# A change to a kernel

A Trainium2 kernel in raw Bass. Each change is traced through the code before it is run; then its result is given, and at the end why.

## The inputs

From the reference program:

~~~python
kernel_name = 'mk_perceiver_d1_seqx_r8_8704a6'
~~~

The reference program's inputs, by name, type and shape:

~~~text
x: float32 [1, 64, 256]
ctx_2048: float32 [1, 6272, 256]
L0_xattn_Wq: float32 [256, 256]
L0_xattn_Wk: float32 [256, 256]
L0_xattn_Wv: float32 [256, 256]
L0_attn_wq_codes: float32 [256, 2048]
L0_attn_wq_scales: float32 [8, 2048]
L0_attn_bq: float32 [2048]
L0_attn_wk_codes: float32 [256, 2048]
L0_attn_wk_scales: float32 [8, 2048]
L0_attn_bk: float32 [2048]
L0_attn_wv_codes: float32 [256, 2048]
L0_attn_wv_scales: float32 [8, 2048]
L0_attn_bv: float32 [2048]
L0_attn_wo_codes: float32 [2048, 256]
L0_attn_wo_scales: float32 [64, 256]
L0_attn_bo: float32 [256]
L0_ffn_gate_w: float32 [8, 256]
L0_ffn_gate_bias: float32 [8]
L0_ffn_shared_gw: float32 [704, 256]
L0_ffn_shared_dw: float32 [256, 352]
L0_ffn_up_w: float32 [8, 352, 256]
L0_ffn_down_w: float32 [8, 256, 176]
~~~

## The kernel

This version passes the check below. Parts that the changes do not touch are left out, as marked.

~~~python
from contextlib import ExitStack
import concourse.bass as bass
from concourse import mybir
F32 = mybir.dt.float32
F32R = mybir.dt.float32r
F16 = mybir.dt.float16
U32 = mybir.dt.uint32
ACT = mybir.ActivationFunctionType
ALU = mybir.AluOpType
AX_X = mybir.AxisListType.X
P = 128
N = 64
D = 256
DC = D // P
M = 6272
T = M // P
XH, XD = 32, 8
PAIRS = XH // 2
TERMS = 3
ROWS = TERMS * XD
RT = P // 2
PR = 2 * ROWS
KC = PAIRS * RT // P
VW = XD + 1
CT = 32
CG = P // CT
TRIO = 3
GROUPS = ((0, 0, TRIO), (TRIO * CG, TRIO, TRIO), (2 * TRIO * CG, 2 * TRIO, 2))
POS = XH // CG
HALF = N * XH // 2
SH, SD = 16, 128
HJ = SH // 2
HB = HJ // 2
FEAT = SH * SD
QB = 32
WS = 1024
RING = 2
NSL = DC * FEAT // WS
NB = D // QB
NQKV = 3 * NSL
UNITS = 4 * NSL
E, TOPK, H, HS = 8, 2, 176, 352
HC = H // 2
NR = E // 2 + 1
HID = NR * H
NK = -(-HID // P)
HR = HID - (NK - 1) * P
U = 8
PROJ, KV, TR, PV = 5, 4, 3, -1
FIRST, LAST = -(PROJ + 1), T - PV
HEAD = KV
LOOP0 = 1 - PV
ITERS = (T - PROJ - 1 - LOOP0) // U
LOOP1 = LOOP0 + ITERS * U
LAG = 7
LEAD, DEQ0, DEQ = 4, 0, 3
LN_EPS, RMS_EPS = 1e-5, 1e-6
class Tile:
    def __init__(self, i, c):
        self.i, self.c = i, c
    def ahead(self, k):
        return Tile(self.i, self.c + k)
    def exists(self):
        return self.i is not None or 0 <= self.c < T
    def slot(self, n):
        return self.c % n
    def count(self, per=1, plus=0):
        at = per * self.c + plus
        if self.i is None:
            return at if at > 0 else None
        return self.i * (U * per) + at
    def landed(self):
        n = (self.c // 4 + 1) * 16
        return n if self.i is None else self.i * (16 * U // 4) + n
def steps(engine, body, after):
    for c in range(FIRST, LOOP0):
        body(Tile(None, c))
        if c in after:
            after[c]()
    with engine.Fori(0, ITERS) as i:
        for j in range(U):
            body(Tile(i, LOOP0 + j))
    for c in range(LOOP1, LAST + 1):
        body(Tile(None, c))
def wait(engine, semaphore, count):
    if count is not None:
        engine.wait_ge(semaphore, count)
def perceiver(nc, x, ctx_t, xwq, xwkv, codes, scales, wo_scales, qkv_bias, bo, gate_w, gate_bias,
              up_w, down_w, eye, expert_ids, pair_heads, out):
    with ExitStack() as stack:
        def sb(name, shape, dt=F32):
            return stack.enter_context(nc.sbuf_tensor(name, shape, dt))
        def sem(name):
            return stack.enter_context(nc.semaphore(name))
        once = {}
        def ready(name):
            if name not in once:
                once[name] = sem(name)
            return once[name]
# ... lines 100 to 102 left out
        eps_rms = sb("eps_rms", [P, 1])
# ... lines 104 to 120 left out
        ctx_lo = sb("ctx_lo", [P, 2, DC, P], F32R)
        k_sq = sb("k_sq", [P, 2, D])
        k_ss = sb("k_ss", [P, 2, XH])
        k_ln = sb("k_ln", [P, 2, XH])
        k_r = sb("k_r", [P, 2, XH])
        k_n = sb("k_n", [P, 2, D])
        k12 = sb("k12", [P, 4, PAIRS, RT], F16)
        v_sb = sb("v_sb", [P, 8, XH, VW])
        kT = sb("kT", [P, 4, KC, P], F16)
        q_blk = sb("q_blk", [P, KC, 2, N], F16)
        blk_mask = sb("blk_mask", [P, 2])
        zeros = sb("zeros", [P, 512], F16)
        room = sb("room", [P, 4 * HALF])
        probs = room[:, 0:4 * HALF].rearrange("p (s h n) -> p s h n", s=2, h=2)
        hT = sb("hT", [P, DC, N])
        row_sum = sb("row_sum", [P, 1])
        spread = sb("spread", [P, P])
        bn = sb("bn", [P, 6])
        mv = sb("mv", [P, 2])
        mv_twin = sb("mv_twin", [P, 2])
        var = sb("var", [P, 4])
        root = sb("root", [P, 1])
        rs = sb("rs", [P, 1])
        q_f = sb("q_f", [N, D])
        q_sq = sb("q_sq", [N, D])
        q_ss = sb("q_ss", [N, 3, XH])
        q_n = sb("q_n", [N, D])
        q_room = sb("q_room", [N, PAIRS, RT], F16)
        o_sb = sb("o_sb", [P, POS, N])
        o_den = sb("o_den", [P, XH // DC])
        o_cat = sb("o_cat", [P, XH // DC, XD])
        x1 = sb("x1", [P, P])
        x1b = sb("x1b", [P, P])
        x2 = sb("x2", [P, P])
        qk_sb = room[:, 0:FEAT].rearrange("p (w s n) -> p w s n", w=2, s=2)
        v_tok = room[:, FEAT:FEAT + 1024]
        pT = room[:, 3072:3584].rearrange("p (i m) -> p i m", m=P)
        s_p = room[:, 3584:4096].rearrange("p (i b k) -> p i b k", b=2, k=N)
# ... lines 159 to 174 left out
        g_we = sb("g_we", [P, E // 2])
        sig, act_g = (room[:, k * HID:(k + 1) * HID].rearrange("p (r n) -> p r n", n=H) for k in range(2))
        hid = room[:, 2 * HID:3 * HID]
        heT = room[:, 3 * HID:3 * HID + NK * P].rearrange("p (i m) -> p i m", m=P)
        ps = stack.enter_context(nc.psum_tensor("ps", [P, 8, 512], F32))
        ps_scores = [ps[:, 0:2, :], ps[:, 2:4, :]]
        ps_kv = [ps[:, 4, :], ps[:, 5, :]]
        ps_o = [ps[:, 6, 0:2 * TRIO * N], ps[:, 7, 0:2 * N]]
        ps_oT = ps[:, 0, 0:XH // DC * VW].rearrange("p (r v) -> p r v", v=VW)
        ps_qk = [[ps[:, 0, :], ps[:, 2, :]], [ps[:, 1, :], ps[:, 3, :]]]
        ps_qkT = [[ps[:, 6, :], ps[:, 0, :]], [ps[:, 7, :], ps[:, 1, :]]]
        ps_v = [ps[:, 4, :], ps[:, 5, :]]
        ps_s = [ps[:, 2 + s, 0:2 * P] for s in range(2)]
        ps_pT = [ps[:, 6 + s, 0:2 * P] for s in range(2)]
        ps_oTh = [[ps[:, 2 * s + b, 0:HB * N].rearrange("p (j n) -> p j n", n=N) for b in range(2)] for s in range(2)]
        ps_turned = ps[:, 5, 0:P]
        ps_wo, ps_down, ps_gate = ps[:, 7, 0:P], ps[:, 6, 0:P], ps[:, 7, 0:E]
        ps_hT = [ps[:, bank, 0:P] for bank in (5, 7, 0, 1)]
        ctx_in = [sem(f"ctx_in{k}") for k in range(4)]
        ctx_hi_done, ctx_lo_done = sem("ctx_hi_done"), sem("ctx_lo_done")
        kv_mm, sq_done, ss_done = sem("kv_mm"), sem("sq_done"), sem("ss_done")
        ln_done, r_done, kn_done = sem("ln_done"), sem("r_done"), sem("kn_done")
        k1_done, k2_done, v_done = sem("k1_done"), sem("k2_done"), sem("v_done")
        keys_in = [sem(f"keys_in{k}") for k in range(4)]
        scores_mm, exp_done, pv_done = sem("scores_mm"), sem("exp_done"), sem("pv_done")
        codes_in = [sem(f"codes_in{k}") for k in range(RING)]
        scales_in = [sem(f"scales_in{k}") for k in range(RING)]
        ring_free = [sem(f"ring_free{k}") for k in range(RING)]
        qk_mm, v_mm, q_out, k_out, v_out = sem("qk_mm"), sem("v_mm"), sem("q_out"), sem("k_out"), sem("v_out")
        att_qT, att_kT, biased = sem("att_qT"), sem("att_kT"), sem("biased")
        att_mm, att_max, att_shifted = sem("att_mm"), sem("att_max"), sem("att_shifted")
        att_exp, att_sum, att_inv, att_p = sem("att_exp"), sem("att_sum"), sem("att_inv"), sem("att_p")
        pT_mm, pT_out, oT_mm, oT_out = sem("pT_mm"), sem("pT_out"), sem("oT_mm"), sem("oT_out")
        up_mm, sig_done, gs_done, hid_done, hT_mm, hT_out = (
            sem("up_mm"), sem("sig_done"), sem("gs_done"), sem("hid_done"), sem("hT_mm"), sem("hT_out"))
        q_parts = q_room[:, :, 0:PR].rearrange("p r (h a d) -> p r h a d", h=2, a=TERMS)
        def kv_bank(tile):
            if tile.i is None and tile.c in (2, 3):
                return ps[:, 9 - tile.c, :]
            return ps_kv[tile.slot(2)]
        def key_parts(tile):
            return k12[:, tile.slot(4), :, 0:PR].rearrange("p r (h a d) -> p r h a d", h=2, a=TERMS)
        def key_part(tile, a):
            return key_parts(tile)[:, :, :, a, :]
        block = stack.enter_context(nc.Block())
        @block.sync
        def _(sp):
            sp.dma_start(x_sb[:], x).then_inc(ready("x_in"), 16)
            sp.dma_start(wkv_f[:, 1], xwkv[:, 1]).then_inc(ready("wkv_in1"), 16)
            def load(t):
                if t >= 4:
                    sp.wait_ge(ctx_hi_done, t - 3)
                    sp.wait_ge(ctx_lo_done, t - 3)
                sp.dma_start(ctx_f[:, t % 4], ctx_t[t]).then_inc(ctx_in[t % 4], 16)
            def turn(t):
                sp.wait_ge(k2_done, t + 1)
                if t >= 4:
                    sp.wait_ge(scores_mm, 2 * t - 6)
                rows = k12[:, t % 4].rearrange("p r w -> p (r w)")
                sp.dma_start_transpose(kT[:, t % 4], rows).then_inc(keys_in[t % 4], 16)
            def load_codes(u):
                sp.dma_start(w_all[:, u], codes[:, u]).then_inc(codes_in[u % RING], 16)
            def load_scales(u):
                sp.wait_ge(ring_free[u % RING], u // RING + 1)
                if u < NQKV:
                    sp.dma_start(s_ring[:, u % RING, 0:512], scales[u].unsqueeze(1).to_broadcast(
                        [NB, P // NB, 512])).then_inc(scales_in[u % RING], 16)
                else:
                    sp.dma_start(s_ring[:, u % RING], wo_scales[u - NQKV].unsqueeze(0).to_broadcast(
                        [QB, P // QB, WS])).then_inc(scales_in[u % RING], 16)
            def load_experts():
                for r in range(NR):
                    sp.dma_start(up_sb[:, :, r], up_w[:, :, r]).then_inc(ready("up_in"), 16)
                sp.dma_start(dn_sb[:], down_w).then_inc(ready("down_in"), 16)
# ... lines 249 to 271 left out
        def _(pool):
            def norm_scale(name):
                pool.wait_ge(ready(name + "_var"), 6)
                nc.gpsimd.tensor_tensor(rs[:], var[:, 3:4], root[:], ALU.pow).then_inc(ready(name + "_scale"), 1)
            pool.memset(zeros[:], 0.0).then_inc(ready("zeros"), 1)
            pool.memset(q_room[:, :, PR:RT], 0.0).then_inc(ready("pads"), 1)
            pool.memset(k12[:, :, :, PR:RT], 0.0).then_inc(ready("pads"), 1)
            pool.memset(v_sb[:, :, :, XD], 1.0).then_inc(ready("v_ones"), 1)
            for k in range(RING):
                pool.memset(s_ring[0:1, k, 0:1], 0.0).then_inc(ring_free[k], 1)
            pool.memset(root[:], -0.5)
            pool.memset(minus[:], -1.0 / D).then_inc(ready("minus"), 1)
            pool.wait_ge(ready("eye_in"), 16)
            nc.gpsimd.tensor_tensor(twins[:], ident[:, 0:N].unsqueeze(1).to_broadcast([P, DC, N]),
                                    ident[:, N:P].unsqueeze(1).to_broadcast([P, DC, N]), ALU.add).then_inc(
                ready("twins"), 1)
            nc.gpsimd.tensor_copy(ident16[:], ident[:]).then_inc(ready("ident16"), 1)
            def dequantise(u):
                pool.wait_ge(codes_in[u % RING], (u // RING + 1) * 16)
                pool.wait_ge(scales_in[u % RING], (u // RING + 1) * 16)
                if u < NQKV:
                    w = w_all[:, u].rearrange("p (c n) -> p c n", c=DC)
                    s = s_ring[:, u % RING, 0:512].unsqueeze(1).to_broadcast([P, DC, 512])
                else:
                    w, s = w_all[:, u], s_ring[:, u % RING]
                nc.gpsimd.tensor_tensor(w, w, s, ALU.mult).then_inc(ring_free[u % RING], 1)
            def second_part(keys):
                wait(pool, k1_done, keys.count(plus=1))
                nc.gpsimd.tensor_tensor(
                    key_part(keys, 2),
                    k_n[:, keys.slot(2)].rearrange("p (r h d) -> p r h d", h=2, d=XD),
                    key_part(keys, 0), ALU.subtract).then_inc(k2_done, 1)
            for c in range(FIRST, LAST + 1):
                t = Tile(None, c)
                split, keys = t.ahead(PROJ + 1), t.ahead(TR)
                if keys.exists() and c < 0:
                    second_part(keys)
                if split.exists():
                    wait(pool, ctx_hi_done, split.count(plus=1))
                    nc.gpsimd.tensor_tensor(ctx_lo[:, split.slot(2)], ctx_f[:, split.slot(4)],
                                            ctx_hi[:, split.slot(2)].bitcast(F32),
                                            ALU.subtract).then_inc(ctx_lo_done, 1)
                if keys.exists() and c >= 0:
                    second_part(keys)
                u, piece = divmod(c - DEQ0, DEQ)
                if 0 <= u < UNITS and piece == 0:
                    dequantise(u)
                if split.c == 0:
                    norm_scale("ln1")
            norm_scale("ln2")
            norm_scale("ln3")
        def twin_statistics(act, name):
            act.wait_ge(ready(name + "_stats"), 2)
            nc.scalar.activation(mv_twin[N:P], mv[0:N], ACT.Copy).then_inc(ready(name + "_var"), 1)
        @block.scalar
        def _(act):
# ... lines 328 to 331 left out
            def rounded_weights(c):
                act.wait_ge(ready(f"wkv_in{c}"), 16)
                nc.scalar.activation(wkv_hi[:, c], wkv_f[:, c], ACT.Copy).then_inc(ready(f"wkv_hi{c}"), 1)
            def rounded_context(t):
                act.wait_ge(ctx_in[t], 16)
                nc.scalar.activation(ctx_hi[:, t], ctx_f[:, t], ACT.Copy).then_inc(ctx_hi_done, 1)
# ... lines 338 to 343 left out
            def queries_copied():
                act.wait_ge(ready("q_mm"), 1)
                act.wait_ge(ready("ln1_scale"), 1)
                nc.scalar.activation(q_f[:], ps[0:N, 0, 0:D], ACT.Copy, scale=rs[0:N]).then_inc(
                    ready("q_copied"), 1)
                act.wait_ge(ready("q_copied"), 1)
                nc.scalar.activation(q_sq[:], q_f[:], ACT.Square).then_inc(ready("q_sq"), 1)
            def queries_rms():
                act.wait_ge(ready("q_ss"), 1)
                nc.scalar.activation(q_ss[:, 1], q_ss[:, 0], ACT.Ln, bias=eps_rms[0:N],
                                     scale=1.0 / XD).then_inc(ready("q_ln"), 1)
                act.wait_ge(ready("q_ln"), 1)
                nc.scalar.activation(q_ss[:, 2], q_ss[:, 1], ACT.Exp, scale=-0.5).then_inc(ready("q_r"), 1)
            def exps(t, half):
                wait(act, scores_mm, t.count(2, half + 1))
                wait(act, pv_done, t.count(2, half - 3))
                nc.scalar.activation(probs[:, t.slot(2), half], ps_scores[half].rearrange("p b n -> p (b n)"),
                                     ACT.Exp).then_inc(exp_done, 1)
            def step(t):
                if t.exists():
                    exps(t, 0)
                r = t.ahead(KV)
                if r.exists():
                    a = r.slot(2)
                    wait(act, kv_mm, r.count(plus=1))
                    wait(act, ss_done, r.count(plus=-1))
                    nc.scalar.activation(k_sq[:, a], kv_bank(r)[:, 0:D], ACT.Square).then_inc(sq_done, 1)
                if r.i is None and r.c == 1:
                    queries_rms()
                if r.i is None and 0 <= r.c < HEAD:
                    nc.scalar.activation(v_sb[:, r.slot(8), :, 0:XD], kv_bank(r)[:, D:2 * D].rearrange(
                        "p (h d) -> p h d", d=XD), ACT.Copy).then_inc(v_done, 1)
                if t.exists():
                    exps(t, 1)
                if r.exists():
                    wait(act, ss_done, r.count(plus=1))
                    nc.scalar.activation(k_ln[:, a], k_ss[:, a], ACT.Ln, bias=eps_rms[:],
                                         scale=1.0 / XD).then_inc(ln_done, 1)
                    wait(act, ln_done, r.count(plus=1))
                    wait(act, kn_done, r.count(plus=-1))
                    nc.scalar.activation(k_r[:, a], k_ln[:, a], ACT.Exp, scale=-0.5).then_inc(r_done, 1)
            steps(act, step, {-4: queries_copied})
            act.wait_ge(pv_done, 2 * T)
            nc.scalar.activation(o_sb[:, 2 * TRIO:POS].rearrange("p a n -> p (a n)"), ps_o[1], ACT.Copy).then_inc(
                ready("o_pairs"), 1)
            twin_statistics(act, "ln2")
            act.wait_ge(ready("ln2_scale"), 1)
            for s in range(2):
                act.wait_ge(qk_mm, 2 * s + 1)
                nc.scalar.activation(qk_sb[:, 0, s], ps_qk[0][s], ACT.Copy, scale=rs[:]).then_inc(q_out, 1)
                act.wait_ge(qk_mm, 2 * s + 2)
                nc.scalar.activation(qk_sb[:, 1, s], ps_qk[1][s], ACT.Copy, scale=rs[:]).then_inc(k_out, 1)
            for s in range(2):
                pairs = slice(2 * s, 2 * s + 2)
                act.wait_ge(att_shifted, s + 1)
                nc.scalar.activation(s_p[:, pairs], s_p[:, pairs], ACT.Exp, scale=float(SD) ** -0.5).then_inc(att_exp, 1)
                act.wait_ge(v_mm, s + 1)
                nc.scalar.activation(v_tok[:, s * 512:(s + 1) * 512], ps_v[s], ACT.Copy, scale=rs[:]).then_inc(
                    v_out, 1)
                act.wait_ge(pT_mm, s + 1)
                nc.scalar.activation(pT[:, pairs], ps_pT[s].rearrange("p (i m) -> p i m", m=P),
                                     ACT.Copy).then_inc(pT_out, 1)
            nc.scalar.preload_act_table(ACT.Sigmoid)
            twin_statistics(act, "ln3")
            act.wait_ge(ready("gate_mm"), 1)
            act.wait_ge(ready("ln3_scale"), 1)
            nc.scalar.activation(g_sc[:], ps_gate, ACT.Sigmoid, scale=rs[:]).then_inc(ready("gate_scores"), 1)
            def hidden_out(i):
                act.wait_ge(hT_mm, i + 1)
                rows = P if i < NK - 1 else HR
                nc.scalar.activation(heT[0:rows, i], ps_hT[i % 4][0:rows], ACT.Copy).then_inc(hT_out, 1)
            for r in range(NR):
                act.wait_ge(up_mm, r + 1)
                nc.scalar.activation(sig[:, r], ps[:, r, 0:H], ACT.Sigmoid, scale=rs[:]).then_inc(sig_done, 1)
            for i in range(NK):
                hidden_out(i)
        def layernorm_dve(dve, name, src):
# ... lines 421 to 424 left out
            nc.vector.tensor_scalar(spread[:], twins[:].rearrange("p c n -> p (c n)"), row_sum[:], None,
                                    ALU.mult).then_inc(ready(name + "_spread"), 1)
            st = ready(name + "_stats")
            nc.vector.bn_stats(bn[:], src).then_inc(st, 1)
# ... lines 429 to 432 left out
        def variance_dve(dve, name):
# ... lines 434 to 436 left out
            dve.wait_ge(v, 2)
            nc.vector.tensor_scalar(var[:, 0:1], mv[:, 0:1], mv_twin[:, 0:1], 0.5, ALU.subtract, ALU.mult).then_inc(v, 1)
            nc.vector.tensor_scalar(var[:, 1:2], mv[:, 1:2], mv_twin[:, 1:2], 0.5, ALU.add, ALU.mult).then_inc(v, 1)
            dve.wait_ge(v, 4)
            nc.vector.scalar_tensor_tensor(var[:, 2:3], var[:, 0:1], var[:, 0:1], var[:, 1:2], ALU.mult,
                                           ALU.add).then_inc(v, 1)
            dve.wait_ge(v, 5)
            nc.vector.tensor_scalar(var[:, 3:4], var[:, 2:3], LN_EPS, None, ALU.add).then_inc(v, 1)
        @block.vector
        def _(dve):
            nc.vector.memset(eps_rms[:], RMS_EPS).then_inc(ready("eps_set"), 1)
            dve.wait_ge(ready("x_in"), 16)
            layernorm_dve(dve, "ln1", x_sb[:])
# ... lines 450 to 456 left out
            qp = q_n[:].rearrange("p (r h d) -> p r h d", h=2, d=XD)
            def queries_squared():
                dve.wait_ge(ready("q_sq"), 1)
                nc.vector.tensor_reduce(q_ss[:, 0], q_sq[:].rearrange("p (h d) -> p h d", d=XD), AX_X,
                                        ALU.add).then_inc(ready("q_ss"), 1)
            def queries_split():
                dve.wait_ge(ready("q_r"), 1)
                nc.vector.scalar_tensor_tensor(
                    qn, q_f[:].rearrange("p (h d) -> p h d", d=XD), float(XD) ** -0.5,
                    q_ss[:, 2].unsqueeze(2).to_broadcast([N, XH, XD]), ALU.mult, ALU.mult).then_inc(
                    ready("q_n"), 1)
                dve.wait_ge(ready("q_n"), 1)
                for a in (0, 2):
                    nc.vector.tensor_copy(q_parts[:, :, :, a, :], qp).then_inc(ready("q_parts"), 1)
                dve.wait_ge(ready("q_parts"), 2)
                nc.vector.tensor_tensor(q_parts[:, :, :, 1, :], qp, q_parts[:, :, :, 0, :],
                                        ALU.subtract).then_inc(ready("q_parts"), 1)
            def queries_placed():
                dve.wait_ge(ready("qT_mm"), 1)
                dve.wait_ge(ready("mask_in"), 16)
                q_t = ps[:, 1, :].bitcast(F16)[:, 0:KC * N].rearrange("p (c n) -> p c n", c=KC)
                for s in range(2):
                    nc.vector.tensor_scalar(q_blk[:, :, s], q_t, blk_mask[:, s:s + 1], None,
                                            ALU.mult).then_inc(ready("q_blk"), 1)
            def split_context(t):
                split = t.ahead(PROJ + 1)
                if split.i is None and split.c < 2:
                    return
                if split.exists():
                    a = split.slot(4)
                    n = (split.c // 4 + 1) * 16
                    dve.wait_ge(ctx_in[a], n if split.i is None else split.i * (16 * U // 4) + n)
                    if split.i is None and split.c == 2:
                        dve.wait_ge(ctx_hi_done, 2)
                    wait(dve, kv_mm, split.count(plus=-1))
                    nc.vector.tensor_copy(ctx_hi[:, split.slot(2)], ctx_f[:, a]).then_inc(ctx_hi_done, 1)
            def keys_summed(r):
                wait(dve, sq_done, r.count(plus=1))
                wait(dve, ln_done, r.count(plus=-1))
                nc.vector.tensor_reduce(k_ss[:, r.slot(2)], k_sq[:, r.slot(2)].rearrange(
                    "p (h d) -> p h d", d=XD), AX_X, ALU.add).then_inc(ss_done, 1)
            def values_copied(r):
                wait(dve, kv_mm, r.count(plus=1))
                wait(dve, pv_done, r.count(2, -10))
                if r.i is None and r.c == HEAD:
                    dve.wait_ge(v_done, HEAD)
                nc.vector.tensor_copy(
                    v_sb[:, r.slot(8), :, 0:XD],
                    kv_bank(r)[:, D:2 * D].rearrange("p (h d) -> p h d", d=XD)).then_inc(v_done, 1)
            def keys_scaled(r):
                kn = k_n[:, r.slot(2)].rearrange("p (h d) -> p h d", d=XD)
                wait(dve, r_done, r.count(plus=1))
                wait(dve, k2_done, r.count(plus=-1))
                nc.vector.tensor_tensor(
                    kn, kv_bank(r)[:, 0:D].rearrange("p (h d) -> p h d", d=XD),
                    k_r[:, r.slot(2)].unsqueeze(2).to_broadcast([P, XH, XD]), ALU.mult).then_inc(kn_done, 1)
                wait(dve, kn_done, r.count(plus=1))
                back = r.ahead(-4)
                if back.exists():
                    dve.wait_ge(keys_in[back.slot(4)], back.landed())
                pairs = k_n[:, r.slot(2)].rearrange("p (r h d) -> p r h d", h=2, d=XD)
                nc.vector.tensor_copy(key_parts(r)[:, :, :, 0:2, :], pairs.unsqueeze(3).to_broadcast(
                    [P, PAIRS, 2, 2, XD])).then_inc(k1_done, 1)
            def step(t):
                r = t.ahead(KV)
                if r.i is None and r.c < HEAD:
                    if r.exists():
                        keys_summed(r)
                    split_context(t)
                    if r.c == 1:
                        queries_split()
                    if r.exists():
                        keys_scaled(r)
                else:
                    split_context(t)
                    if r.exists():
                        keys_summed(r)
                        values_copied(r)
                        keys_scaled(r)
            steps(dve, step, {-4: queries_squared, -3: queries_placed})
            dve.wait_ge(pv_done, 2 * T - 1)
            nc.vector.tensor_copy(o_sb[:, 0:2 * TRIO].rearrange("p a n -> p (a n)"), ps_o[0]).then_inc(
                ready("o_trios"), 1)
            dve.wait_ge(ready("oT_cross"), 1)
            nc.vector.reciprocal(o_den[:], ps_oT[:, :, XD]).then_inc(ready("o_den"), 1)
            dve.wait_ge(ready("o_den"), 1)
            nc.vector.tensor_tensor(o_cat[:], ps_oT[:, :, 0:XD],
                                    o_den[:].unsqueeze(2).to_broadcast([P, XH // DC, XD]), ALU.mult).then_inc(
                ready("o_cat"), 1)
            dve.wait_ge(ready("o_cat"), 1)
            nc.vector.scalar_tensor_tensor(x1[:], x_sb[:], 1.0, o_cat[:].rearrange("p h d -> p (h d)"), ALU.mult, ALU.add,
                                           accum_out=row_sum[:]).then_inc(ready("x1"), 1)
            dve.wait_ge(ready("x1"), 1)
# ... lines 550 to 553 left out
            def turned(w, s, turned_mm):
                dve.wait_ge(turned_mm, s + 1)
                heads = slice(s * HB, (s + 1) * HB)
                nc.vector.tensor_tensor(
                    qkT[:, w, heads], ps_qkT[w][s].rearrange("p (j b n) -> p j b n", j=HB, b=2),
                    bias_t[:, w].rearrange("p (b j) -> p j b", b=2)[:, heads].unsqueeze(3).to_broadcast([SD, HB, 2, N]),
                    ALU.add).then_inc(biased, 1)
            def shifted(s):
                sc = ps_s[s].rearrange("p (i b k) -> p i b k", i=2, b=2)
                pairs = slice(2 * s, 2 * s + 2)
                dve.wait_ge(att_mm, s + 1)
                nc.vector.tensor_reduce(s_max[:, pairs], sc, AX_X, ALU.max).then_inc(att_max, 1)
                dve.wait_ge(att_max, s + 1)
                nc.vector.tensor_tensor(s_p[:, pairs], sc, s_max[:, pairs].unsqueeze(3).to_broadcast([P, 2, 2, N]),
                                        ALU.subtract).then_inc(att_shifted, 1)
            def normalised(s):
                pairs = slice(2 * s, 2 * s + 2)
                dve.wait_ge(att_exp, s + 1)
                nc.vector.tensor_reduce(s_sum[:, pairs], s_p[:, pairs], AX_X, ALU.add).then_inc(att_sum, 1)
                dve.wait_ge(att_sum, s + 1)
                nc.vector.reciprocal(s_inv[:, pairs], s_sum[:, pairs]).then_inc(att_inv, 1)
                dve.wait_ge(att_inv, s + 1)
                nc.vector.tensor_tensor(s_p[:, pairs], s_p[:, pairs], s_inv[:, pairs].unsqueeze(3).to_broadcast(
                    [P, 2, 2, N]), ALU.mult).then_inc(att_p, 1)
            def values_out(s):
                heads = slice(s * HB, (s + 1) * HB)
                dve.wait_ge(oT_mm, s + 1)
                for b in range(2):
                    nc.vector.tensor_tensor(
                        oT[:, b, heads], ps_oTh[s][b],
                        bias_t[:, 2, b * HJ + s * HB:b * HJ + (s + 1) * HB].unsqueeze(2).to_broadcast([SD, HB, N]),
                        ALU.add).then_inc(oT_out, 1)
# ... lines 586 to 596 left out
            dve.wait_ge(ready("x1b"), 1)
            nc.vector.scalar_tensor_tensor(x2[:], ps_wo, 1.0, x1b[:], ALU.mult, ALU.add, accum_out=row_sum[:]).then_inc(
                ready("x2"), 1)
            dve.wait_ge(ready("x2"), 1)
# ... lines 601 to 604 left out
            def link(i):
                route[0] += 1
                i.then_inc(r, 1)
                dve.wait_ge(r, route[0])
# ... lines 609 to 618 left out
            for a in range(2):
                nc.vector.tensor_scalar(g_we[a * N:(a + 1) * N], g_w[a * N:(a + 1) * N, a * E // 2:(a + 1) * E // 2],
                                        g_sum[a * N:(a + 1) * N, 1:2], rs[a * N:(a + 1) * N], ALU.mult,
                                        ALU.mult).then_inc(ready("weights"), 1)
            for r in range(NR):
                gate, up = ps[:, r, 0:H], ps[:, r, H:2 * H]
                scale = rs[:] if r == 0 else g_we[:, r - 1:r]
                dve.wait_ge(sig_done, r + 1)
                nc.vector.scalar_tensor_tensor(act_g[:, r], gate, rs[:], sig[:, r], ALU.mult,
                                               ALU.mult).then_inc(gs_done, 1)
                dve.wait_ge(gs_done, r + 1)
                if r == 1:
                    dve.wait_ge(ready("weights"), 2)
                nc.vector.scalar_tensor_tensor(hid[:, r * H:(r + 1) * H], up, scale, act_g[:, r], ALU.mult,
                                               ALU.mult).then_inc(hid_done, 1)
            dve.wait_ge(ready("down_mm"), 1)
            nc.vector.tensor_tensor(x1[:], ps_down, x2[:], ALU.add).then_inc(ready("y"), 1)
        @block.tensor
        def _(pe):
            def turn_centred(name, src, given):
                pe.wait_ge(given, 1)
                nc.tensor.matmul(ps_turned, src, ident[:], start=True, stop=False)
                pe.wait_ge(ready(name + "_spread"), 1)
                pe.wait_ge(ready("minus"), 1)
                nc.tensor.matmul(ps_turned, minus[:], spread[:], start=False, stop=True).then_inc(
                    ready(name + "_hT_mm"), 1)
            def keep_busy(n):
                for _ in range(n):
                    nc.tensor.matmul(ps[:, 3, :], zeros[:, 0:P], zeros[:], start=True, stop=True, skip_group_check=True)
            def contract(dst, rhs, **flags):
                for c in range(DC):
                    last = nc.tensor.matmul(dst, hT[:, c, :], rhs(c), start=(c == 0), stop=(c == DC - 1))
                return last
# ... lines 652 to 657 left out
            def queries_mm():
                pe.wait_ge(ready("wq_in"), 16)
                pe.wait_ge(ready("ln1_hT"), 1)
                contract(ps[0:N, 0, 0:D], lambda c: wq_sb[:, c, :]).then_inc(ready("q_mm"), 1)
            def queries_turned():
                pe.wait_ge(ready("q_parts"), 3)
                pe.wait_ge(ready("ident16"), 1)
                pe.wait_ge(ready("pads"), 2)
                flat = q_room[:].rearrange("p r w -> p (r w)")
                for c in range(KC):
                    last = nc.tensor.transpose(ps[:, 1, :].bitcast(F16)[:, c * N:(c + 1) * N],
                                               flat[:, c * P:(c + 1) * P], ident16[0:N, 0:N])
                last.then_inc(ready("qT_mm"), 1)
            def scores(t, half):
                if half == 0:
                    if t.i is None and t.c == 0:
                        pe.wait_ge(ready("q_blk"), 2)
                        pe.wait_ge(ready("v_ones"), 1)
                    pe.wait_ge(keys_in[t.slot(4)], t.landed())
                wait(pe, exp_done, t.count(2, half - 1))
                for k in range(PAIRS // 2):
                    r = half * PAIRS // 2 + k
                    e, at = k % 2, k // 2 * P
                    rows = slice(e * RT, e * RT + PR)
                    last = nc.tensor.matmul(ps_scores[half][:, e, at:at + P], kT[rows, t.slot(4), r // 2],
                                            q_blk[rows, r // 2].rearrange("p h n -> p (h n)"), start=(k < 2),
                                            stop=(k >= PAIRS // 2 - 2), skip_group_check=True)
                last.then_inc(scores_mm, 1)
            def values(t, group):
                if group == 0 and t.i is None and t.c == 0:
                    pe.wait_ge(v_done, HEAD)
                    pe.wait_ge(kn_done, HEAD)
                    for sums in ps_o:
                        nc.tensor.matmul(sums, zeros[:, 0:P], zeros[:, 0:sums.shape[1]], start=True, stop=True,
                                         skip_group_check=True)
                first, at, heads = GROUPS[group]
                if group < 2:
                    wait(pe, exp_done, t.count(2, group + 1))
                if group == 0:
                    wait(pe, v_done, t.count(plus=1))
                at = at % (2 * TRIO) * N
                moving = probs[:, t.slot(2)].rearrange("p h n -> p (h n)")
                for j in range(CG):
                    slot = first + heads * j
                    last = nc.tensor.matmul(ps_o[group // 2][CT * j:CT * j + heads * VW, at:at + heads * N],
                                            v_sb[:, t.slot(8), slot:slot + heads].rearrange("p h v -> p (h v)"),
                                            moving[:, slot * N:(slot + heads) * N], start=False, stop=False,
                                            skip_group_check=True)
                if group > 0:
                    last.then_inc(pv_done, 1)
            def project_context(kv):
                wait(pe, ctx_hi_done, kv.count(plus=1))
                if kv.i is not None or kv.c >= 6:
                    wait(pe, v_done, kv.count(plus=-1))
                    wait(pe, kn_done, kv.count(plus=-1))
                elif kv.c >= 4:
                    pe.wait_ge(v_done, kv.c - 3)
                    pe.wait_ge(kn_done, kv.c - 3)
                a, dst = kv.slot(2), kv_bank(kv)
                for c in range(DC):
                    if kv.i is None and kv.c == 0:
                        pe.wait_ge(ready(f"wkv_hi{c}"), 1)
                    nc.tensor.matmul(dst, ctx_hi[:, a, c], wkv_hi[:, c], start=(c == 0), stop=False)
                    if kv.i is None and kv.c == 0:
                        pe.wait_ge(ready(f"wkv_lo{c}"), 1)
                    nc.tensor.matmul(dst, ctx_hi[:, a, c], wkv_lo[:, c], start=False, stop=False)
                wait(pe, ctx_lo_done, kv.count(plus=1))
                for c in range(DC):
                    last = nc.tensor.matmul(dst, ctx_lo[:, a, c], wkv_hi[:, c], start=False, stop=(c == DC - 1))
                last.then_inc(kv_mm, 1)
            def step(t):
                pv, kv = t.ahead(PV), t.ahead(PROJ)
                for half in range(2):
                    if t.exists():
                        scores(t, half)
                for group in range(len(GROUPS)):
                    if pv.exists():
                        values(pv, group)
                if t.i is None and t.c == 0:
                    project_context(kv.ahead(-1))
                if kv.exists() and not (t.i is None and t.c == -1):
                    project_context(kv)
            steps(pe, step, {-5: queries_mm, -2: queries_turned})
            pe.wait_ge(ready("o_trios"), 1)
            pick = ident[:].rearrange("p (j v) -> p j v", v=CT)
            for at in range(POS):
                if at == 2 * TRIO:
                    pe.wait_ge(ready("o_pairs"), 1)
                own = at % TRIO * VW
                c, k = divmod(at, CG)
                last = nc.tensor.matmul(ps_oT[c * N:(c + 1) * N, k * CG:(k + 1) * CG], o_sb[:, at],
                                        pick[:, :, own:own + VW], start=True, stop=True, skip_group_check=True)
# ... lines 750 to 755 left out
            def project(dst, w, s):
                for c in range(DC):
                    for b in range(2):
                        last = nc.tensor.matmul(dst[b * N:(b + 1) * N], hT[:, c, :],
                                                w_all[:, 3 * (2 * b + s) + w, c * 512:(c + 1) * 512],
                                                start=(c == 0), stop=(c == DC - 1), skip_group_check=True)
                return last
            def turn_heads(w, s, copied, done):
                pe.wait_ge(copied, s + 1)
                for j in range(HB):
                    last = nc.tensor.transpose(ps_qkT[w][s][:, j * P:(j + 1) * P],
                                               qk_sb[:, w, s, j * SD:(j + 1) * SD], ident[:])
                last.then_inc(done, 1)
            def attend(s):
                pe.wait_ge(biased, 2 * s + 2)
                for j in range(s * HB, (s + 1) * HB):
                    a, i = j % 2, j // 2 % 2
                    for b in range(2):
                        at = (2 * i + b) * N
                        last = nc.tensor.matmul(ps_s[s][a * N:(a + 1) * N, at:at + N], qkT[:, 0, j, b],
                                                qkT[:, 1, j, b], start=True, stop=True, skip_group_check=True)
                last.then_inc(att_mm, 1)
            def turn_probs(s):
                pe.wait_ge(att_p, s + 1)
                for i in range(2):
                    last = nc.tensor.transpose(ps_pT[s][:, i * P:(i + 1) * P],
                                               s_p[:, 2 * s + i].rearrange("p b k -> p (b k)"), ident[:])
                last.then_inc(pT_mm, 1)
            def weigh(s):
                pe.wait_ge(v_out, s + 1)
                pe.wait_ge(pT_out, s + 1)
                for j in range(s * HB, (s + 1) * HB):
                    a, i = j % 2, j // 2
                    for b in range(2):
                        last = nc.tensor.matmul(ps_oTh[s][b][:, j % HB], v_tok[b * N:(b + 1) * N, j * SD:(j + 1) * SD],
                                                pT[b * N:(b + 1) * N, i, a * N:(a + 1) * N], start=True, stop=True,
                                                skip_group_check=True)
                last.then_inc(oT_mm, 1)
            wo = w_all[:, NQKV:].rearrange("p s (h n) -> p (s h) n", n=D)
            def join_heads(s):
                pe.wait_ge(oT_out, 2 * s + 2)
                for j in range(s * HB, (s + 1) * HB):
                    for b in range(2):
                        for c in range(DC):
                            last = nc.tensor.matmul(ps_wo[c * N:(c + 1) * N], oT[:, b, j],
                                                    wo[:, b * HJ + j, c * P:(c + 1) * P], start=(j == 0 and b == 0),
                                                    stop=(j == HJ - 1 and b == 1), skip_group_check=True)
                return last
# ... lines 804 to 833 left out
            def go_up(r):
                for c in range(DC):
                    for a in range(2):
                        last = nc.tensor.matmul(ps[a * N:(a + 1) * N, r, 0:2 * H], hT[:, c, :], up_sb[:, c, r, a],
                                                start=(c == 0), stop=(c == DC - 1), skip_group_check=True)
                last.then_inc(up_mm, 1)
            def turn_hidden(i):
                cols = hid[:, i * P:min(HID, (i + 1) * P)]
                pe.wait_ge(hid_done, (min(HID, (i + 1) * P) - 1) // H + 1)
                if i >= 4:
                    pe.wait_ge(hT_out, i - 3)
                nc.tensor.transpose(ps_hT[i % 4][0:cols.shape[1]], cols, ident[:]).then_inc(hT_mm, 1)
            def go_down(i):
                rows = P if i < NK - 1 else HR
                pe.wait_ge(hT_out, i + 1)
                for a in range(2):
                    for c in range(DC):
                        last = nc.tensor.matmul(ps_down[c * N:(c + 1) * N], heT[0:rows, i, a * N:(a + 1) * N],
                                                dn_sb[0:rows, i, a, c * P:(c + 1) * P], start=(i == 0 and a == 0),
                                                stop=(i == NK - 1 and a == 1), skip_group_check=True)
                return last
# ... lines 855 to 870 left out
def kernel(x, ctx_2048, L0_xattn_Wq, L0_xattn_Wk, L0_xattn_Wv, L0_attn_wq_codes, L0_attn_wq_scales,
# ... lines 872 to 878 left out
    def rows(w):
        w = np.asarray(w)
        return w.reshape(NB, DC, P // NB, w.shape[1]).transpose(0, 2, 1, 3).reshape(P, DC, w.shape[1])
    def halves(a):
        a = np.asarray(a)
        return a.reshape(-1, NB, DC, P // NB).transpose(0, 2, 1, 3).reshape(a.shape)
# ... lines 885 to 887 left out
    pairs = [half * PAIRS // 2 + k % 2 * (PAIRS // 4) + k // 2 for half in range(2) for k in range(PAIRS // 2)]
# ... lines 889 to 893 left out
    def v_cols(w):
        w = np.asarray(w)
        return w.reshape(-1, SH, P // QB, QB).transpose(0, 1, 3, 2).reshape(w.shape)
# ... lines 897 to 913 left out
    arrays = {
# ... lines 915 to 930 left out
        "expert_ids": np.tile(np.arange(E, dtype=np.float32), (P, 1)),
# ... lines 932 to 935 left out
    args = [nc.dram_tensor(n, a.shape, mybir.dt.from_np(a.dtype), kind="ExternalInput").ap()
            for n, a in arrays.items()]
    out = nc.dram_tensor("out", (P, P), F32, kind="ExternalOutput").ap()
# ... lines 939 to 943 left out
~~~

## The check

Each version is built for the chip and then run in the instruction-level simulator with its race detector on. The run must end, and the outputs must be finite and agree with the reference within bounds. A version can fail by a data race, a semaphore race, a deadlock, NaN or inf, wrong values, a read of memory that it has not written, or a refusal by the build. The simulator fills memory that was never written with NaN and refuses most reads of bytes that still belong to an earlier tile.

## Change 1, to the kernel above

~~~diff
--- before.py
+++ after.py
@@ -46,15 +46,18 @@
 NK = -(-HID // P)
 HR = HID - (NK - 1) * P
 U = 8
-PROJ, KV, TR, PV = 5, 4, 3, -1
-FIRST, LAST = -(PROJ + 1), T - PV
-HEAD = KV
-LOOP0 = 1 - PV
-ITERS = (T - PROJ - 1 - LOOP0) // U
+PROJ, KV, TR, PV = 5, 5, 4, -1
+FIRST, LAST = -(PROJ + 2), T - PV
+HEAD = 4
+LOOP0 = 4
+PAIR0, PAIR1 = 3, T - PROJ - 2
+ITERS = (T - PROJ - 2 - LOOP0) // U
 LOOP1 = LOOP0 + ITERS * U
 LAG = 7
 LEAD, DEQ0, DEQ = 4, 0, 3
 LN_EPS, RMS_EPS = 1e-5, 1e-6
+def singly(t):
+    return t.i is None and (t.c < PAIR0 or t.c > PAIR1)
 class Tile:
     def __init__(self, i, c):
         self.i, self.c = i, c
@@ -64,6 +67,10 @@
         return self.i is not None or 0 <= self.c < T
     def slot(self, n):
         return self.c % n
+    def odd(self):
+        return self.c % 2 == 1
+    def probs_slot(self):
+        return 0 if self.odd() else 1 + self.c // 2 % 2
     def count(self, per=1, plus=0):
         at = per * self.c + plus
         if self.i is None:
@@ -130,8 +137,8 @@
         q_blk = sb("q_blk", [P, KC, 2, N], F16)
         blk_mask = sb("blk_mask", [P, 2])
         zeros = sb("zeros", [P, 512], F16)
-        room = sb("room", [P, 4 * HALF])
-        probs = room[:, 0:4 * HALF].rearrange("p (s h n) -> p s h n", s=2, h=2)
+        room = sb("room", [P, 6 * HALF])
+        probs = room[:].rearrange("p (s h n) -> p s h n", s=3, h=2)
         hT = sb("hT", [P, DC, N])
         row_sum = sb("row_sum", [P, 1])
         spread = sb("spread", [P, P])
@@ -194,7 +201,7 @@
         ctx_hi_done, ctx_lo_done = sem("ctx_hi_done"), sem("ctx_lo_done")
         kv_mm, sq_done, ss_done = sem("kv_mm"), sem("sq_done"), sem("ss_done")
         ln_done, r_done, kn_done = sem("ln_done"), sem("r_done"), sem("kn_done")
-        k1_done, k2_done, v_done = sem("k1_done"), sem("k2_done"), sem("v_done")
+        k2_done, v_done = sem("k2_done"), sem("v_done")
         keys_in = [sem(f"keys_in{k}") for k in range(4)]
         scores_mm, exp_done, pv_done = sem("scores_mm"), sem("exp_done"), sem("pv_done")
         codes_in = [sem(f"codes_in{k}") for k in range(RING)]
@@ -296,24 +303,24 @@
                     w, s = w_all[:, u], s_ring[:, u % RING]
                 nc.gpsimd.tensor_tensor(w, w, s, ALU.mult).then_inc(ring_free[u % RING], 1)
             def second_part(keys):
-                wait(pool, k1_done, keys.count(plus=1))
+                wait(pool, kn_done, keys.count(plus=1))
                 nc.gpsimd.tensor_tensor(
                     key_part(keys, 2),
                     k_n[:, keys.slot(2)].rearrange("p (r h d) -> p r h d", h=2, d=XD),
                     key_part(keys, 0), ALU.subtract).then_inc(k2_done, 1)
             for c in range(FIRST, LAST + 1):
                 t = Tile(None, c)
-                split, keys = t.ahead(PROJ + 1), t.ahead(TR)
-                if keys.exists() and c < 0:
+                split, keys = t.ahead(PROJ + 2), t.ahead(TR)
+                if keys.exists() and c < -1:
                     second_part(keys)
                 if split.exists():
                     wait(pool, ctx_hi_done, split.count(plus=1))
                     nc.gpsimd.tensor_tensor(ctx_lo[:, split.slot(2)], ctx_f[:, split.slot(4)],
                                             ctx_hi[:, split.slot(2)].bitcast(F32),
                                             ALU.subtract).then_inc(ctx_lo_done, 1)
-                if keys.exists() and c >= 0:
+                if keys.exists() and c >= -1:
                     second_part(keys)
-                u, piece = divmod(c - DEQ0, DEQ)
+                u, piece = divmod(c + 1 - DEQ0, DEQ)
                 if 0 <= u < UNITS and piece == 0:
                     dequantise(u)
                 if split.c == 0:
@@ -356,32 +363,52 @@
                 nc.scalar.activation(q_ss[:, 2], q_ss[:, 1], ACT.Exp, scale=-0.5).then_inc(ready("q_r"), 1)
             def exps(t, half):
                 wait(act, scores_mm, t.count(2, half + 1))
-                wait(act, pv_done, t.count(2, half - 3))
-                nc.scalar.activation(probs[:, t.slot(2), half], ps_scores[half].rearrange("p b n -> p (b n)"),
+                wait(act, pv_done, t.count(2, half - 3 if t.odd() else half - 7))
+                nc.scalar.activation(probs[:, t.probs_slot(), half], ps_scores[half].rearrange("p b n -> p (b n)"),
                                      ACT.Exp).then_inc(exp_done, 1)
-            def step(t):
-                if t.exists():
-                    exps(t, 0)
-                r = t.ahead(KV)
-                if r.exists():
-                    a = r.slot(2)
-                    wait(act, kv_mm, r.count(plus=1))
-                    wait(act, ss_done, r.count(plus=-1))
-                    nc.scalar.activation(k_sq[:, a], kv_bank(r)[:, 0:D], ACT.Square).then_inc(sq_done, 1)
+            def keys_squared(r):
+                wait(act, kv_mm, r.count(plus=1))
+                wait(act, ss_done, r.count(plus=-1))
+                nc.scalar.activation(k_sq[:, r.slot(2)], kv_bank(r)[:, 0:D], ACT.Square).then_inc(sq_done, 1)
                 if r.i is None and r.c == 1:
                     queries_rms()
-                if r.i is None and 0 <= r.c < HEAD:
+                if r.i is None and r.c < HEAD:
                     nc.scalar.activation(v_sb[:, r.slot(8), :, 0:XD], kv_bank(r)[:, D:2 * D].rearrange(
                         "p (h d) -> p h d", d=XD), ACT.Copy).then_inc(v_done, 1)
-                if t.exists():
+            def keys_rms(r):
+                a = r.slot(2)
+                wait(act, ss_done, r.count(plus=1))
+                nc.scalar.activation(k_ln[:, a], k_ss[:, a], ACT.Ln, bias=eps_rms[:],
+                                     scale=1.0 / XD).then_inc(ln_done, 1)
+                wait(act, ln_done, r.count(plus=1))
+                wait(act, kn_done, r.count(plus=-1))
+                nc.scalar.activation(k_r[:, a], k_ln[:, a], ACT.Exp, scale=-0.5).then_inc(r_done, 1)
+            def step(t):
+                r = t.ahead(KV)
+                if singly(t):
+                    r = t.ahead(KV - 1)
+                    if t.exists():
+                        exps(t, 0)
+                    if r.exists():
+                        keys_squared(r)
+                    if t.exists():
+                        exps(t, 1)
+                    if r.exists():
+                        keys_rms(r)
+                    return
+                if not t.odd():
+                    keys_squared(r)
+                if t.i is None and t.c == PAIR0:
+                    exps(t, 0)
+                    keys_squared(r.ahead(-1))
                     exps(t, 1)
-                if r.exists():
-                    wait(act, ss_done, r.count(plus=1))
-                    nc.scalar.activation(k_ln[:, a], k_ss[:, a], ACT.Ln, bias=eps_rms[:],
-                                         scale=1.0 / XD).then_inc(ln_done, 1)
-                    wait(act, ln_done, r.count(plus=1))
-                    wait(act, kn_done, r.count(plus=-1))
-                    nc.scalar.activation(k_r[:, a], k_ln[:, a], ACT.Exp, scale=-0.5).then_inc(r_done, 1)
+                    keys_rms(r.ahead(-1))
+                else:
+                    exps(t, 0)
+                    exps(t, 1)
+                if t.odd():
+                    keys_squared(r)
+                keys_rms(r)
             steps(act, step, {-4: queries_copied})
             act.wait_ge(pv_done, 2 * T)
             nc.scalar.activation(o_sb[:, 2 * TRIO:POS].rearrange("p a n -> p (a n)"), ps_o[1], ACT.Copy).then_inc(
@@ -479,7 +506,7 @@
                     nc.vector.tensor_scalar(q_blk[:, :, s], q_t, blk_mask[:, s:s + 1], None,
                                             ALU.mult).then_inc(ready("q_blk"), 1)
             def split_context(t):
-                split = t.ahead(PROJ + 1)
+                split = t.ahead(PROJ + 2)
                 if split.i is None and split.c < 2:
                     return
                 if split.exists():
@@ -497,7 +524,7 @@
                     "p (h d) -> p h d", d=XD), AX_X, ALU.add).then_inc(ss_done, 1)
             def values_copied(r):
                 wait(dve, kv_mm, r.count(plus=1))
-                wait(dve, pv_done, r.count(2, -10))
+                wait(dve, pv_done, r.count(2, -14))
                 if r.i is None and r.c == HEAD:
                     dve.wait_ge(v_done, HEAD)
                 nc.vector.tensor_copy(
@@ -509,14 +536,15 @@
                 wait(dve, k2_done, r.count(plus=-1))
                 nc.vector.tensor_tensor(
                     kn, kv_bank(r)[:, 0:D].rearrange("p (h d) -> p h d", d=XD),
-                    k_r[:, r.slot(2)].unsqueeze(2).to_broadcast([P, XH, XD]), ALU.mult).then_inc(kn_done, 1)
-                wait(dve, kn_done, r.count(plus=1))
+                    k_r[:, r.slot(2)].unsqueeze(2).to_broadcast([P, XH, XD]), ALU.mult)
                 back = r.ahead(-4)
                 if back.exists():
                     dve.wait_ge(keys_in[back.slot(4)], back.landed())
-                pairs = k_n[:, r.slot(2)].rearrange("p (r h d) -> p r h d", h=2, d=XD)
-                nc.vector.tensor_copy(key_parts(r)[:, :, :, 0:2, :], pairs.unsqueeze(3).to_broadcast(
-                    [P, PAIRS, 2, 2, XD])).then_inc(k1_done, 1)
+                nc.vector.tensor_tensor(
+                    key_parts(r)[:, :, :, 0:2, :],
+                    kv_bank(r)[:, 0:D].rearrange("p (r h d) -> p r h d", h=2, d=XD).unsqueeze(3).to_broadcast([P, PAIRS, 2, 2, XD]),
+                    k_r[:, r.slot(2)].rearrange("p (r h) -> p r h", h=2).unsqueeze(3).unsqueeze(4).to_broadcast([P, PAIRS, 2, 2, XD]),
+                    ALU.mult).then_inc(kn_done, 1)
             def step(t):
                 r = t.ahead(KV)
                 if r.i is None and r.c < HEAD:
@@ -527,13 +555,12 @@
                         queries_split()
                     if r.exists():
                         keys_scaled(r)
-                else:
+                elif r.exists():
+                    keys_summed(r)
                     split_context(t)
-                    if r.exists():
-                        keys_summed(r)
-                        values_copied(r)
-                        keys_scaled(r)
-            steps(dve, step, {-4: queries_squared, -3: queries_placed})
+                    values_copied(r)
+                    keys_scaled(r)
+            steps(dve, step, {-5: queries_squared, -4: queries_placed})
             dve.wait_ge(pv_done, 2 * T - 1)
             nc.vector.tensor_copy(o_sb[:, 0:2 * TRIO].rearrange("p a n -> p (a n)"), ps_o[0]).then_inc(
                 ready("o_trios"), 1)
@@ -696,7 +723,7 @@
                 if group == 0:
                     wait(pe, v_done, t.count(plus=1))
                 at = at % (2 * TRIO) * N
-                moving = probs[:, t.slot(2)].rearrange("p h n -> p (h n)")
+                moving = probs[:, t.probs_slot()].rearrange("p h n -> p (h n)")
                 for j in range(CG):
                     slot = first + heads * j
                     last = nc.tensor.matmul(ps_o[group // 2][CT * j:CT * j + heads * VW, at:at + heads * N],
@@ -726,17 +753,25 @@
                     last = nc.tensor.matmul(dst, ctx_lo[:, a, c], wkv_hi[:, c], start=False, stop=(c == DC - 1))
                 last.then_inc(kv_mm, 1)
             def step(t):
-                pv, kv = t.ahead(PV), t.ahead(PROJ)
+                kv, pv = t.ahead(PROJ), t.ahead(PV)
                 for half in range(2):
                     if t.exists():
                         scores(t, half)
-                for group in range(len(GROUPS)):
-                    if pv.exists():
-                        values(pv, group)
-                if t.i is None and t.c == 0:
-                    project_context(kv.ahead(-1))
-                if kv.exists() and not (t.i is None and t.c == -1):
+                if singly(t):
+                    for group in range(len(GROUPS)):
+                        if pv.exists():
+                            values(pv, group)
+                    if t.c == 0:
+                        project_context(kv.ahead(-1))
+                    if kv.exists() and t.c != -1:
+                        project_context(kv)
+                elif t.odd():
                     project_context(kv)
+                    project_context(kv.ahead(1))
+                else:
+                    for k in (pv.ahead(-1), pv):
+                        for group in range(len(GROUPS)):
+                            values(k, group)
             steps(pe, step, {-5: queries_mm, -2: queries_turned})
             pe.wait_ge(ready("o_trios"), 1)
             pick = ident[:].rearrange("p (j v) -> p j v", v=CT)
~~~

### Trace

1. The hunks, in order.
   - Constants: KV=5, TR=4, FIRST=-7, LAST=50, HEAD=4, LOOP0=4, PAIR0=3. T = 6272/128 = 49, so PAIR1=42, ITERS=38//8=4, LOOP1=36. `singly` is new.
   - Tile: `odd` and `probs_slot` (odd tiles 0, even tiles 1 or 2).
   - `room`/`probs` grow to three slots.
   - `k1_done` is removed.
   - Pool: `second_part` waits `kn_done`. Split is c+7, keys c+4, dequantise c+1.
   - ACT: `exps` bounds; `keys_squared` and `keys_rms` are split out; the step has single and paired forms.
   - DVE: split is c+7; the `v_sb` wait becomes 2r-14; k12 parts 0 and 1 are computed directly from PSUM and `k_r`; the step order and callback keys change.
   - PE: `values` uses `probs_slot`; the step projects two tiles on odd c and runs two `values` on even c.

2. Probs slots. Tile 4 uses slot 1, last used by tile 0. `exps(4,0)` waits pv_done 8+0-7=1. Group 1 of tile 0 has then completed, covering positions 0..23, which include half 0 (0..15). Half 1 waits 2, which is all of tile 0. Odd tile 5 waits 10-3=7, group 1 of tile 3, and its half 1 waits 8. These bounds close the reuse.

3. v_sb has 8 slots. `values_copied(8)` waits 16-14=2, both increments of tile 0. Tile 10 waits 6, tile 2 complete, issued at PE c=4. This closes.

4. Pool schedule. Old c=-1 did keys 2 then split 5; new c=-2 does the same. Old c=0 did split 6 then keys 3; new c=-1 does the same. Dequantise u=0 moves to c=-1, the same place relative to the splits. UNITS=16 gives the last one at c=44, inside range.

5. Could PE deadlock at the entry to the pairs? At c=2 it does values(1) and project(7). At c=3, after scores(3), it does project(8), needing kn_done 7, and project(9), needing kn_done 8. Tile 7 is squared by ACT at PAIR0 through `keys_squared(r.ahead(-1))`, between exps(3,0) and exps(3,1), both of whose scores precede the projections. `keys_rms(7)` follows, then DVE `keys_scaled(7)` brings kn_done to 8. ACT's `keys_squared(8)` needs kv_mm 9, given by project(8). At c=4 ACT squares 9 with kv_mm 10, from c=3. No cycle appears here.

6. PE coverage. Projections: singles up to 7 (with 4 and 5 at c=0), pairs 8,9 through 46,47 at c=41, then 48 at c=43. Values: c=4 takes 2 and 3, c=42 takes 40 and 41, c=43 takes 42. Each tile appears once. In the loop, c=4..11 with 8i added keeps the parity and every slot.

7. DVE head. At c=-1, `keys_summed(4)` now precedes `split_context` for tile 6. It needs sq_done 5, hence project(4) at PE c=0. That needs split(4) from c=-3 and scores(0). Split 6 needs kv_mm 5, already implied. No cycle.

8. The new key write. Is the Pool read of `k_n` covered, now that the first `tensor_tensor` has no increment? `kn_done` comes from the following DVE instruction. The Trainium skill's TensorE page calls the DVE queue strict FIFO, and the VectorE page says that the next op does not start until the pipe empties when it is held. A trailing engine instruction's completion is thus a plausible but less explicit cover. The new op no longer reads `k_n`, so its own RAW wait is unnecessary. `k12` reuse is guarded by `keys_in` of r-4.

9. Legality of that op. It has one PSUM input and one SBUF input, so the one-PSUM-input rule holds. The shape is [P,16,2,2,8], four free dims. The output's a and d are contiguous (steps 8 and 1), so it reduces to three. The PSUM input merges r and h, and so does `k_r`. Each fits three dims once merged. The skill's DVE operand page names `s3s3d3_tt` as three 3-D patterns; whether the builder merges is not shown, a residual build risk.

10. ACT coverage, listed by tile. Singles c=-4..2 use `r = t.ahead(KV - 1)`, tiles 0..6. PAIR0 handles 7 and 8. Pair steps c=4..42 use `t.ahead(KV)`, tiles 9..47. At c=43, `singly` is true because 43 > 42, so r = 43+4 = 47. Does anything skip it? `r.exists()` holds since 47 < 49, so tile 47 is squared and normalised a second time. c=44 handles 48, and c=45 gives 49, which does not exist. The total is 50 passes for 49 tiles.

11. Consequences for the counts. After c=42, sq_done, ln_done and r_done each reach 48. The repeat at c=43 raises each to 49. DVE at c=43 has r=48 and `keys_summed(48)` waits sq_done 49, which the repeat satisfies. It reads k_sq slot 0, while ACT's real `keys_squared(48)` at c=44 writes slot 0 after only kv_mm 49 and ss_done 47. Nothing orders that write against the DVE read.

12. More unordered pairs from the repeat.
   - `keys_rms(47)` waits ln_done 48, already met, so its Exp reads k_ln just written by its own Ln with no effective wait. FIFO queueing does not make a same-engine read-after-write safe; the VectorE page measures this for a ScalarE accumulator too.
   - It writes k_r slot 1 after kn_done 46, while DVE `keys_scaled(47)` reads slot 1 after r_done 48. `kn_done` 48 would be needed.
   - The repeated Square reads bank 5 while DVE `values_copied(47)` or `keys_scaled(47)` may read bank 5. The skill's PSUM page counts reads against reads in one bank as a collision.

13. Could this hang instead? The final counts exceed every wait (49), pv_done still reaches 98, and no increment is missing. It does not hang. Wrong values for tile 48 may follow, but the unordered accesses exist on every schedule and come first.

14. Forecast: the paired main stretch and the slot bounds hold. The ACT tail repeats tile 47, producing unordered accesses to k_r, k_ln, k_sq and bank 5. The race detector should report a data race. The smaller alternatives are a build refusal over the new operand's dims, or the early sq_done being named as a semaphore race.

Verdict before the run: it fails with a data race (chance of passing: 5 in 100).

### Result

The version failed with a data race.

~~~text
PsumBankConflict: PSUM bank conflict (core 0): Activation READ(ps) and the earlier DVE READ(ps) both use PSUM bank 5, partitions 0-31, and nothing orders them: the earlier instruction is DVE instruction #253 and engine Activation is only synchronized with DVE instructions through #252.
Prior Instruction I-1571 : DVE TensorCopy wait:S[pv_done]>=80 out=[dt.float32@v_sb_set+2016:[[2304, 128], [9, 32], [1, 8]]] in=[dt.float32@ps_set+2816:[[4096, 128], [1, 256]]]  update:S[v_done]++1
Current Instruction I-1068 : ACT Activation wait:S[ss_done]>=46 out=[dt.float32@k_sq_set+256:[[512, 128], [1, 256]]] in=[dt.float32@ps_set+2560:[[4096, 128], [1, 256]], 0, 1, 0] func=ActivationFunctionType.Square  update:S[sq_done]++1
~~~

## Trying a fix

Step 10 found it. DVE's copy (`pv_done` 80 = 2*47-14) reads tile 47's bank 5; ACT's repeated Square (`ss_done` 46) reads it at c=43. `KV - 1` suits only the head singles; tail singles must continue at `KV`, with tile 48, as DVE does.

~~~diff
--- before.py
+++ after.py
@@ -387,5 +387,5 @@
                 r = t.ahead(KV)
                 if singly(t):
-                    r = t.ahead(KV - 1)
+                    r = t.ahead(KV - 1 if t.c < PAIR0 else KV)
                     if t.exists():
                         exps(t, 0)
~~~

ACT now takes tiles 0..6, 7 and 8, 9..47, then 48 at c=43, so each count ends at 49 without a repeat. Square of 48 needs `kv_mm` 49, whose projection follows `scores(43, 1)` and waits only for `kn_done` and `v_done` 47, so no cycle with `exps(43, 1)` appears. The remaining risk is a hidden fault after the tile loop, where `room` is reused and lines are left out. Chance of passing: 88 in 100.

The patched version passed the check.

The run confirms that tile 48 at c=43 ends the repeat without a deadlock; the patched version was not run on a chip. The patch cures the fault and keeps the pairing. Two phrases in the forecast are false. "each count ends at 49": `exp_done` ends at 98. "waits only for `kn_done` and `v_done` 47": the projection also waits for `ctx_hi_done` 49 and `ctx_lo_done` 49.

## Why change 1 failed

The Trainium skill's PSUM page decides the case: accesses by two engines to one bank and quadrant must be ordered, reads included. Before the change every ACT step used `t.ahead(KV)`, so each tile was squared once, ahead of DVE's reads through `keys_summed`. A chip is exposed too: overlapping ACT and DVE reads raise `PSUM_COLLISION` and mostly return wrong data.

The trace in hindsight. The forecast of a data race was right. Step 10 decided it by listing ACT's tiles, and step 12 named the reported pair in bank 5. Step 13 is false in "The final counts exceed every wait (49)": of the counts per tile, `sq_done`, `ln_done` and `r_done` end at 50, while `kv_mm`, `ss_done` and `kn_done` end at 49, which still satisfies the waits. The result settles the build doubt of step 9, since the program was built. Step 8's cover for the `k_n` write remains a plausible argument: the patched version keeps those lines, and no run tested them alone. The further hazards of steps 11 and 12, on `k_sq`, `k_r` and `k_ln`, come from the repeat and are absent in the patched version.

To carry over. When a software pipeline switches between single and paired steps with different lookaheads, list the tile each engine handles on both sides of each switch, and check that none is repeated or skipped.
